# Moving the integer-to-float and half-precision conversions of the set-up phase from GpSimd to ScalarE, with matching reordering of the edge-splitting work and the first summing step

A Trainium2 kernel in raw Bass, reviewed for correctness before it was run.

## The reference

~~~python
import numpy as np
import jax
import jax.numpy as jnp
def _softmax(x, axis=-1):
    return jax.nn.softmax(x, axis=axis)
def _gelu(x):
    return jax.nn.gelu(x, approximate=True)
def _silu(x):
    return jax.nn.silu(x)
def _sigmoid(x):
    return jax.nn.sigmoid(x)
def _layernorm(x, axis=-1, eps=1e-05):
    m = jnp.mean(x, axis=axis, keepdims=True)
    v = jnp.var(x, axis=axis, keepdims=True)
    return (x - m) / jnp.sqrt(v + eps)
def _scatter_add(tgt, idx, src, axis=0):
    return tgt.at[idx].add(src)
def _segment_sum(src, seg, n):
    return jax.ops.segment_sum(src, seg, n)
kernel_name = 'mk_gnn_preln_d1_gnn_r8_056af2'
def setup_inputs(seed: int=0):
    np.random.seed(seed)
    _w = jnp.asarray
    def _rec_inputs():
        import jax
        import jax.numpy as jnp
        _gk = jax.random.key(seed)
        x = -0.000202 + 1 * jax.random.normal(jax.random.fold_in(_gk, 1), (6250, 128), jnp.float32)
        _s = jax.random.randint(jax.random.fold_in(_gk, 2), (50000,), 0, 6250, jnp.int32)
        _d = jax.random.randint(jax.random.fold_in(_gk, 3), (50000,), 0, 6250, jnp.int32)
        _loop = jnp.arange(6250, dtype=jnp.int32)
        src = jnp.concatenate([_s, _d, _loop])
        dst = jnp.concatenate([_d, _s, _loop])
        _o = jnp.argsort(dst, stable=True)
        src = src[_o]
        dst = dst[_o]
        edge_attr_128 = -8.16379e-05 + 0.999858 * jax.random.normal(jax.random.fold_in(_gk, 12), (106250, 128), jnp.float32)
        return (x, src, dst, edge_attr_128)
    x, src, dst, edge_attr_128 = _rec_inputs()
    def _L0_gnn_setup():
        import jax, jax.numpy as jnp
        import numpy as np
        N_NODES = 6250
        N_EDGES = 100000
        NODE_DIM = 128
        EDGE_DIM = 128
        OUT_FEATS = 128
        key = jax.random.key(seed)
        k1, k2, k3, k4, k5, k6 = jax.random.split(key, 6)
        node_features = jax.random.normal(k1, (N_NODES, NODE_DIM), dtype=jnp.float32)
        edge_features = jax.random.normal(k2, (N_EDGES, EDGE_DIM), dtype=jnp.float32)
        src = jax.random.randint(k3, (N_EDGES,), 0, N_NODES, dtype=jnp.int32)
        dst = jax.random.randint(k4, (N_EDGES,), 0, N_NODES, dtype=jnp.int32)
        in_dim = 2 * NODE_DIM + EDGE_DIM
        W = jax.random.normal(k5, (OUT_FEATS, in_dim), dtype=jnp.float32) / np.sqrt(in_dim)
        b = jax.random.normal(k6, (OUT_FEATS,), dtype=jnp.float32) * 0.01
        return {'node_features': node_features, 'edge_features': edge_features, 'src': src, 'dst': dst, 'W': W, 'b': b}
    _L0_gnn_all = _L0_gnn_setup()
    _L0_gnn_in = {k: v for k, v in _L0_gnn_all.items() if k in ('W', 'b')}
    del _L0_gnn_all
    return {'x': x, 'src': src, 'dst': dst, 'edge_attr_128': edge_attr_128, 'L0_gnn_W': _L0_gnn_in['W'], 'L0_gnn_b': _L0_gnn_in['b']}
def reference(x, src, dst, edge_attr_128, L0_gnn_W, L0_gnn_b):
    import jax
    import jax.numpy as jnp
    def _L0_gnn_ref(node_features, edge_features, src, dst, W, b):
        import jax, jax.numpy as jnp
        import numpy as np
        N_NODES = 6250
        N_EDGES = 100000
        NODE_DIM = 128
        EDGE_DIM = 128
        OUT_FEATS = 128
        agg_src = jax.ops.segment_sum(node_features[src], dst, num_segments=N_NODES)
        agg_edge = jax.ops.segment_sum(edge_features, dst, num_segments=N_NODES)
        h = jnp.concatenate([node_features, agg_src, agg_edge], axis=1)
        h = h @ W.T + b
        return jax.nn.relu(h)
    h = jnp.maximum(_layernorm(x, axis=-1), 0.0)
    x = x + _L0_gnn_ref(h, edge_attr_128, src, dst, L0_gnn_W, L0_gnn_b)
    return x
_drawn_inputs = setup_inputs
def setup_inputs(seed=0):
    import zlib
    import numpy as np
    out = dict(_drawn_inputs(seed))
    spreads = {}
    factors = {'L0_gnn_b': 27.172}
    for name, (base, spread) in spreads.items():
        noise = np.random.default_rng([zlib.crc32(name.encode()), seed]).standard_normal(out[name].shape)
        drawn = base * np.exp(spread * noise) if base else spread * noise
        out[name] = jnp.asarray(drawn.astype(out[name].dtype))
    for name, factor in factors.items():
        out[name] = (out[name] * factor).astype(out[name].dtype)
    return out
~~~

## The kernel before

This version passed the check below.

Parts that the change does not touch are left out, as marked.

~~~python
import numpy as np
import concourse.bass as bass
import concourse.mybir as mybir
from concourse.alu_op_type import AluOpType as ALU
from contextlib import ExitStack
F32 = mybir.dt.float32
F16 = mybir.dt.float16
BF16 = mybir.dt.bfloat16
I32 = mybir.dt.int32
ACT = mybir.ActivationFunctionType
AX = mybir.AxisListType.X
P = 128
EPS = 1e-5
LO_SCALE = 2.0 ** 11
def build(nc, x, src, dst, edge_attr, w, b, out):
    nodes, feats = x.shape
    edges = src.shape[0]
    assert feats == P
    K = 5
    BATCH = K * P
    FULL = edges // BATCH
    TAIL = edges - FULL * BATCH
    assert 2 <= TAIL <= P and FULL % 2 == 0
    HALF = FULL // 2
    NB = FULL + 1
    ROWS2 = NB - P
    WIN = 48
    NG_ = 4
    NSEL = 4
    TILES = -(-nodes // P)
    LAST = nodes - (TILES - 1) * P
    CT = 7
    CHUNKS = TILES // CT
    assert TILES == CHUNKS * CT
    HALVES = [(0, 4), (4, CT)]
    HT = 4 * P
    COUNTED = HALF * BATCH
    GN = 10
    CW = TILES * GN
    BODY = 8
    PRE = HALF % BODY
    BODIES = HALF // BODY
    GPS = 4
    SB_STEPS = 4
    SB_GROUPS = GPS * SB_STEPS
    SBN = SB_GROUPS * GN
    GROUPS = BODIES * BODY * GPS
    SBS = GROUPS // SB_GROUPS
    SHIFT = 32
    UROWS = COUNTED // SHIFT
    UC = -(-UROWS // P)
    ULAST = UROWS - (UC - 1) * P
    GH = GROUPS // 2
    BIG = 1.0e6
    assert BODY == 2 * SB_STEPS and CW <= 512 and 2 * SBN <= 512 and PRE == 3
    WIDE = 448
    NWIDE = -(-nodes // WIDE)
    AGG = max(NWIDE * WIDE, nodes + WIN, TILES * P)
    assert AGG % 2 == 0 and CHUNKS == 7
    ctx = ExitStack()
    with ctx:
        def sb(name, shape, dt=F32):
            return ctx.enter_context(nc.sbuf_tensor(name, shape, dt))
        def pb(name):
            return ctx.enter_context(nc.psum_tensor(name, [P, 512], F32))
        def sem(name):
            return ctx.enter_context(nc.semaphore(name))
        h_dram = nc.dram_tensor("h_dram", [nodes, 2 * feats], F16, kind="Internal").ap()
        hx = sb("hx", [P, TILES, P])
        xh = sb("xh", [P, TILES * P])
        h16 = xh[:, :].bitcast(F16).rearrange("p (t a f) -> p t a f", a=2, t=TILES)
        x_again = xh[:, :].rearrange("p (t f) -> p t f", t=TILES)
        agg = sb("agg", [P, 2, AGG])
        w_sb = sb("w_sb", [P, 3, P])
        wT = sb("wT", [P, 3, P])
# ... lines 76 to 130 left out
        COUNTS = TILES * SBN
# ... lines 132 to 232 left out
        ADDS = adds_before(BODIES) + 2 + 1 + 4
        block = ctx.enter_context(nc.Block())
        @block.sync
        def _(sp):
            for o, (a, v) in enumerate(((2, dst), (0, src))):
                sp.dma_start(rows_i[:, a, :], v[0:P * BATCH].rearrange("(n e) -> n e", e=BATCH)).then_inc(s_rows[o], 16)
                sp.dma_start(rows_i[0:ROWS2 - 1, a + 1, :],
                             v[P * BATCH:FULL * BATCH].rearrange("(n e) -> n e", e=BATCH)).then_inc(s_rows[o], 16)
                sp.dma_start(rows_i[ROWS2 - 1:ROWS2, a + 1, 0:TAIL],
                             v[FULL * BATCH:edges].rearrange("(n e) -> n e", n=1)).then_inc(s_rows[o], 16)
                sp.dma_start(rows_i[ROWS2 - 1:ROWS2, a + 1, TAIL:BATCH],
                             v[(FULL - 1) * BATCH + TAIL:FULL * BATCH].rearrange("(n e) -> n e", n=1)).then_inc(s_rows[o], 16)
                if o == 0:
                    for c in range(2, CHUNKS):
                        sp.dma_start(hx[:, c * CT:c * CT + full_tiles(c), :],
                                     node_tiles(x, c * CT, c * CT + full_tiles(c))).then_inc(s_x[c], 16)
                    sp.wait_ge(s_xpad, 1)
                    sp.dma_start(hx[0:LAST, TILES - 1, :], x[(TILES - 1) * P:nodes, :]).then_inc(s_x[CHUNKS - 1], 16)
            sp.dma_start(w_sb[:, :, :].rearrange("o c f -> o (c f)"), w).then_inc(s_w, 16)
            sp.dma_start(b_row[0:1, :], b.rearrange("(o f) -> o f", o=1)).then_inc(s_w, 16)
            sp.wait_ge(s_ffill, 1)
            for a, v in ((1, dst), (0, src)):
                sp.dma_start(uv_i[:, a, 0:UC - 1, :],
                             bass.AP(v.tensor, v.offset, [[SHIFT, P], [SHIFT * P, UC - 1], [1, P]])).then_inc(s_uv, 16)
                sp.dma_start(uv_i[0:ULAST, a, UC - 1, :],
                             bass.AP(v.tensor, v.offset + SHIFT * P * (UC - 1), [[SHIFT, ULAST], [1, P]])).then_inc(s_uv, 16)
            for a, v in ((0, src), (1, dst)):
                sp.dma_start(tail_i[0:TAIL, a:a + 1], v[FULL * BATCH:edges].rearrange("(e o) -> e o", o=1)).then_inc(s_tail_i, 16)
# ... lines 261 to 265 left out
            for c in range(CHUNKS):
                sp.wait_ge(s_lo, c + 1)
                t0, t1 = c * CT, c * CT + full_tiles(c)
                sp.dma_start(node_tiles(h_dram, t0, t1),
                             h16[:, t0:t1, :, :].rearrange("p t a f -> p t (a f)")).then_inc(s_hstored, 16)
            sp.dma_start(h_dram[(TILES - 1) * P:nodes, :],
                         h16[0:LAST, TILES - 1, :, :].rearrange("p a f -> p (a f)")).then_inc(s_hstored, 16)
            for i in range(2, PRE):
                sp.wait_ge(s_eused, i - 1)
# ... lines 275 to 291 left out
            for c in range(CHUNKS):
                for a in range(2):
                    sp.wait_ge(s_fo[a], c + 1)
                t0, t1 = c * CT, c * CT + full_tiles(c)
                sp.dma_start(node_tiles(out, t0, t1), hx[:, t0:t1, :]).then_inc(s_out, 16)
            sp.dma_start(out[(TILES - 1) * P:nodes, :], hx[0:LAST, TILES - 1, :]).then_inc(s_out, 16)
            sp.wait_ge(s_out, 16 * (CHUNKS + 1))
        @block.gpsimd
        def _(pool):
            pool.memset(ident[:, :], 0.0).then_inc(s_zero, 1)
            pool.memset(ones[:, :], 1.0).then_inc(s_const, 1)
            pool.wait_ge(s_zero, 1)
            pool.affine_select(out=ident[:, :], in_=ident[:, :], compare_op=ALU.not_equal, fill=1.0, base=0,
                               pattern=[[-1, P]], channel_multiplier=1).then_inc(s_const, 1)
            pool.iota(iota_i[:, :], pattern=[[1, 512]], base=0, channel_multiplier=0).then_inc(s_iota, 1)
            pool.iota(part_i[:, :], pattern=[[0, 1]], base=0, channel_multiplier=1).then_inc(s_iota, 1)
            pool.memset(ones16[:, :], 1.0).then_inc(s_const, 1)
            pool.memset(ones_bf[:, :], 1.0).then_inc(s_const, 1)
            def zero_sums(q):
                pool.memset(agg[:, q // 2, q % 2 * (AGG // 2):(q % 2 + 1) * (AGG // 2)], 0.0).then_inc(s_const, 1)
            for o, a in enumerate((2, 0)):
                if o:
                    zero_sums(0)
                pool.wait_ge(s_rows[o], 16 * 4)
                for z in range(2):
                    n = (P, ROWS2)[z]
                    pool.tensor_copy(out=rows[0:n, a + z, :], in_=rows_i[0:n, a + z, :]).then_inc(s_rowsf, 1)
            for c in range(CHUNKS):
                pool.wait_ge(s_h, c + 1)
                pool.tensor_copy(out=h16[:, c * CT:(c + 1) * CT, 0, :], in_=hx[:, c * CT:(c + 1) * CT, :]).then_inc(s_hi, 1)
                if c < 3:
                    zero_sums(c + 1)
                else:
                    if c == 3:
                        pool.wait_ge(s_tr, 2)
                    pool.wait_ge(s_half_i, c - 2)
                    pool.tensor_copy(out=parts[:, c - 3, :, :], in_=half_i).then_inc(s_parts, 1)
            def gather(rows_, dest, index, done):
                pool.indirect_dma_start(out=dest, out_offset=None, in_=h_dram,
                                        in_offset=bass.IndirectOffsetOnAxis(ap=index, axis=0)).then_inc(done, 16)
            def gather_batch(slot, done):
                for k in range(K):
                    gather(P, gathered[:, slot, k, :, :].rearrange("p a f -> p (a f)"), idx_now[:, slot, k:k + 1], done)
            pool.wait_ge(s_hstored, 16 * (CHUNKS + 1))
            for i in range(PRE):
                pool.wait_ge(s_idx, i + 1)
                gather_batch(i % NG_, s_gath[i % NG_])
            with pool.Fori(0, BODIES) as m:
                for st in range(BODY):
                    pool.wait_ge(s_idx, step_of(m, st) + 1)
                    pool.sem_inc(s_go, 1)
                    gather_batch((PRE + st) % NG_, s_gath[(PRE + st) % NG_])
            pool.wait_ge(s_tail_i, 32)
            pool.wait_ge(s_step, HALF - NG_ + 1)
            gather(TAIL, gathered[0:TAIL, HALF % NG_, 0, :, :].rearrange("p a f -> p (a f)"), tail_i[0:TAIL, 0:1], s_gtail)
            pool.wait_ge(s_flag, 1)
            flag = pool.value_load(flag_i[0:1, 0:1], min_val=0, max_val=1)
            with pool.If(flag != 0):
                with pool.Fori(0, FULL) as n:
                    pool.wait_ge(s_gidx, n + 1)
                    pool.sem_inc(s_go, 1)
                    gather_batch(0, s_gg)
                pool.wait_ge(s_ga, FULL * NWIDE + 1)
                gather(TAIL, gathered[0:TAIL, 0, 0, :, :].rearrange("p a f -> p (a f)"), tail_i[0:TAIL, 0:1], s_gg)
        @block.scalar
        def _(act):
            for c in range(2):
                act.dma_start(hx[:, c * CT:(c + 1) * CT, :], node_tiles(x, c * CT, (c + 1) * CT)).then_inc(s_x[c], 16)
            def deviation(c):
                t = slice(c * CT, (c + 1) * CT)
                act.wait_ge(s_var, c + 1)
                nc.scalar.activation(std[:, t], mv[:, t, 1], ACT.Sqrt, bias=eps[:, :]).then_inc(s_std, 1)
            def h_of(c):
                act.wait_ge(s_norm, c + 1)
                for t in range(c * CT, (c + 1) * CT):
                    last = nc.scalar.activation(hx[:, t, :], hx[:, t, :], ACT.Relu, bias=shift[:, t:t + 1],
                                                scale=rstd[:, t:t + 1])
                last.then_inc(s_h, 1)
            def low_part(c):
                act.wait_ge(s_rest, c + 1)
                nc.scalar.activation(h16[:, c * CT:(c + 1) * CT, 1, :],
                                     h_rest[:, c % 2, :].rearrange("p (t f) -> p t f", t=CT),
                                     ACT.Copy, scale=LO_SCALE).then_inc(s_lo, 1)
            def copy_hT(c):
                for a, (t0, t1) in enumerate(HALVES):
                    n = (t1 - t0) * P
                    act.wait_ge(s_hT, 2 * c + a + 1)
                    nc.scalar.copy(hT[:, a, 0:n], half[a][:, 0:n]).then_inc(s_hTc, 1)
            def copy_node_part(c):
                act.wait_ge(s_rest, c + 1)
                for a, (t0, t1) in enumerate(HALVES):
                    n = (t1 - t0) * P
                    act.wait_ge(s_u, 2 * c + a + 1)
                    nc.scalar.copy(hx[:, c * CT + t0:c * CT + t1, :].rearrange("p t f -> p (t f)"),
                                   half[a][:, 0:n]).then_inc(s_uc, 1)
            deviation(0)
            for c in range(CHUNKS + 2):
                if c + 1 < CHUNKS:
                    deviation(c + 1)
                if c < CHUNKS:
                    h_of(c)
                if c >= 2:
                    copy_node_part(c - 2)
                if 1 <= c <= CHUNKS:
                    low_part(c - 1)
                if c == 1:
                    act.wait_ge(s_wTp, 1)
                    nc.scalar.copy(wT[:, :, :].rearrange("f c o -> f (c o)"), half[1][:, 0:3 * P]).then_inc(s_wT, 1)
                if 1 <= c <= CHUNKS:
                    copy_hT(c - 1)
                if c == 2:
                    act.wait_ge(s_tr, 2)
                    for bank, (k0, k1) in zip(spread, ((0, 3), (3, K))):
                        nc.scalar.copy(idx[:, k0:k1, :], bank[0][:, 0:(k1 - k0) * NB].rearrange("p (k n) -> p k n", n=NB)
                                       ).then_inc(s_idxc, 1)
            def stage(i, slot):
                nc.scalar.copy(idx_now[:, slot, :],
                               idx[:, :, bass.ds(i + HALF, 1)].rearrange("p k o -> p (k o)")).then_inc(s_idx, 1)
            def half_onehots(i, slot):
                act.wait_ge(s_hot, i + 1)
                nc.scalar.copy(onehot16[:, slot, 0, :, :], onehot[:, slot, 1, :, :])
                nc.scalar.activation(onehot16[:, slot, 1, :, :], onehot[:, slot, 1, :, :], ACT.Copy,
                                     scale=1.0 / LO_SCALE).then_inc(s_hot16, 1)
            act.wait_ge(s_idxc, 2)
            for i in range(PRE + 1):
                stage(i, i % NG_)
            for i in range(PRE):
                half_onehots(i, i % 2)
            def act_step(m, st):
                i, slot = step_of(m, st), st // SB_STEPS
                first_body = isinstance(m, int) and m == 0
                act.wait_ge(s_step, i + 2 - NG_)
                stage(i + 1, (PRE + st + 1) % NG_)
                if st % SB_STEPS == 0 and not first_body:
                    act.wait_ge(s_sums, 2 * m + slot - 1)
                for r in range(GPS):
                    n = GPS * (st % SB_STEPS) + r
                    act.wait_ge(s_cnt, m * (BODY * GPS) + (GPS * st + r + 1))
                    nc.scalar.copy(counts[slot][:, :, n * GN:(n + 1) * GN],
                                   cnt[r % 2][:, 0:CW].rearrange("p (a d) -> p a d", d=GN)).then_inc(s_cntc, 1)
# ... lines 432 to 434 left out
            with act.Fori(1, BODIES) as m:
                for st in range(BODY):
                    act_step(m, st)
            act.wait_ge(s_sums, SBS)
            for c in range(CHUNKS):
                t0, t1 = c * CT, c * CT + full_tiles(c)
                act.dma_start(x_again[:, t0:t1, :], node_tiles(x, t0, t1)).then_inc(s_xagain[c], 16)
            act.dma_start(x_again[0:LAST, TILES - 1, :], x[(TILES - 1) * P:nodes, :]).then_inc(s_xagain[CHUNKS - 1], 16)
            act.wait_ge(s_flag, 1)
            flag = act.value_load(flag_i[0:1, 0:1], min_val=0, max_val=1)
            with act.If(flag != 0):
                with act.Fori(0, FULL) as n:
                    act.wait_ge(s_ga, n * NWIDE + 1)
                    nc.scalar.copy(idx_now[:, 0, :], idx[:, :, bass.ds(n, 1)].rearrange("p k o -> p (k o)")).then_inc(s_gidx, 1)
        @block.vector
        def _(dve):
            steps = [0]
            def then(ins):
                steps[0] += 1
                ins.then_inc(s_dve, 1)
                dve.wait_ge(s_dve, steps[0])
            nc.vector.memset(hx[:, TILES - 1, :], 0.0).then_inc(s_xpad, 1)
            nc.vector.memset(uv_i[:, :, UC - 1, :], 0).then_inc(s_ffill, 1)
            then(nc.vector.memset(eps[:, :], EPS))
            def split_bias():
# ... lines 460 to 471 left out
            def find_windows():
                dve.wait_ge(s_rowsf, 2)
                nr = (P, ROWS2)
                for a in range(2):
                    nc.vector.tensor_reduce(lo[0:nr[a], a:a + 1], rows[0:nr[a], 2 + a, :], AX, ALU.min)
                    last = nc.vector.tensor_reduce(hi[0:nr[a], a:a + 1], rows[0:nr[a], 2 + a, :], AX, ALU.max)
                then(last)
                dve.wait_ge(s_const, 3)
                for a in range(2):
                    nc.vector.tensor_scalar(diag[0:nr[a], a, 0:nr[a]], ident[0:nr[a], 0:nr[a]], lo[0:nr[a], a:a + 1], None,
# ... lines 482 to 488 left out
            def use_windows():
                dve.wait_ge(s_base, 1)
                nc.vector.tensor_copy(base[:, :], half[0][:, 0:NB])
                nc.vector.tensor_copy(base_i[0:1, :], half[0][0:1, 0:NB])
                then(nc.vector.tensor_copy(flag_w[0:1, 0:1], half[0][0:1, NB:NB + 1]))
                dve.wait_ge(s_tr, 1)
                for bank, (k0, k1) in zip(spread, ((0, 3), (3, K))):
                    nc.vector.tensor_tensor(rel[:, k0:k1, :], bank[1][:, 0:(k1 - k0) * NB].rearrange("p (k n) -> p k n", n=NB),
                                            base[:, :].unsqueeze(1).broadcast_to([P, k1 - k0, NB]),
                                            ALU.subtract).then_inc(s_trc, 1)
                dve.wait_ge(s_trc, 2)
                dve.wait_ge(s_tail_i, 32)
                nc.vector.tensor_tensor(tail_rel[0:TAIL, :], tail_i[0:TAIL, 1:2], base[0:TAIL, FULL:NB], ALU.subtract)
                for i in range(2):
                    make_onehot(i, i)
            def find_starts():
                dve.wait_ge(s_uv, 64)
                nc.vector.tensor_copy(row0[:, :], uv_i[:, 1, :, 0])
                nc.vector.tensor_scalar(first[:, :], iota[:, 0:GROUPS], float(GN), None, ALU.mult)
                then(nc.vector.tensor_scalar(part32[:, :], part[:, :], float(SHIFT), None, ALU.mult))
                then(nc.vector.tensor_scalar(beyond[:, :], iota[:, 0:P], part32[:, 0:1],
                                             float(COUNTED - SHIFT * P * (UC - 1)), ALU.add, ALU.is_ge))
                then(nc.vector.scalar_tensor_tensor(out=row0[:, UC - 1:UC], in0=beyond[:, 0:1], scalar=BIG,
                                                    in1=row0[:, UC - 1:UC], op0=ALU.mult, op1=ALU.add))
                for c in range(UC):
                    if c >= 2:
                        dve.wait_ge(s_gtu, c - 1)
                    nc.vector.tensor_scalar(first_gt[:, c % 2, :], first[:, :], row0[:, c:c + 1], None,
                                            ALU.is_gt).then_inc(s_gt, 1)
            def split_edges(n):
                v, o = divmod(n, 2)
                if n == 0:
                    dve.wait_ge(s_uv, 64)
                else:
                    dve.wait_ge(s_parts, n)
                shift_, op = ((7, ALU.arith_shift_right), (P - 1, ALU.bitwise_and))[o]
                nc.vector.tensor_scalar(half_i, uv_i[:, v, :, :], shift_, None, op).then_inc(s_half_i, 1)
            dve.wait_ge(s_iota, 2)
            nc.vector.tensor_copy(iota[:, :], iota_i[:, :])
            nc.vector.tensor_copy(iota16[:, :], iota_i[:, :])
            then(nc.vector.tensor_copy(part[:, :], part_i[:, :]))
            for c in range(CHUNKS + 2):
                if c < CHUNKS:
                    dve.wait_ge(s_x[c], 16 if c < CHUNKS - 1 else 32)
                    for t in range(CT):
                        last = nc.vector.bn_stats(stats[:, t, :], hx[:, c * CT + t, :])
                    then(last)
                    for t in range(CT):
                        last = nc.vector.bn_aggr(mv[:, c * CT + t, :], stats[:, t, :])
                    last.then_inc(s_var, 1)
                    dve.wait_ge(s_var, c + 1)
                if 1 <= c <= CHUNKS:
                    t = slice((c - 1) * CT, c * CT)
                    dve.wait_ge(s_std, c)
                    then(nc.vector.reciprocal(rstd[:, t], std[:, t]))
                    nc.vector.scalar_tensor_tensor(out=shift[:, t], in0=mv[:, t, 0], scalar=-1.0, in1=rstd[:, t],
                                                   op0=ALU.mult, op1=ALU.mult).then_inc(s_norm, 1)
                if c >= 2:
                    n = c - 2
                    dve.wait_ge(s_hi, n + 1)
                    if n >= 2:
                        dve.wait_ge(s_lo, n - 1)
                    nc.vector.scalar_tensor_tensor(
                        out=h_rest[:, n % 2, :].rearrange("p (t f) -> p t f", t=CT),
                        in0=h16[:, n * CT:(n + 1) * CT, 0, :], scalar=-1.0, in1=hx[:, n * CT:(n + 1) * CT, :],
                        op0=ALU.mult, op1=ALU.add).then_inc(s_rest, 1)
                if c == 1:
                    find_windows()
                if c == 2:
                    split_bias()
                    use_windows()
                if 3 <= c < 7:
                    split_edges(c - 3)
                if c == 6:
                    find_starts()
            dve.wait_ge(s_start, 1)
            t_start = t_a[:, :, :].rearrange("p j g -> p (j g)")
            then(nc.vector.tensor_scalar(t_start, sums[0][:, 0:GROUPS], -1.0, 0.0, ALU.add, ALU.max))
            for j in range(2):
                last = nc.vector.tensor_scalar(start[:, j, :], t_start, part[:, 0:1], float(j * P // SHIFT),
                                               ALU.subtract, ALU.add)
            then(last)
            dve.wait_ge(s_parts, 4)
            then(nc.vector.scalar_tensor_tensor(out=parts[:, 2, UC - 1, :], in0=beyond[:, :], scalar=float(P),
                                                in1=parts[:, 2, UC - 1, :], op0=ALU.mult, op1=ALU.add))
            for hh in range(2):
                g = slice(hh * GH, (hh + 1) * GH)
                for c in range(UC):
                    n = hh * UC + c
                    if n >= NSEL:
                        dve.wait_ge(s_selu, n + 1 - NSEL)
                    nc.vector.tensor_scalar(select[:, n % NSEL, :, :], start[:, :, g], float(c * P), None,
                                            ALU.is_equal).then_inc(s_sel, 1)
                dve.wait_ge(s_selu, (hh + 1) * UC)
                tile_, lane_, dhi, dlo = (z[:, 0:2 * GH].rearrange("p (j g) -> p j g", j=2) for z in chosen)
                nc.vector.tensor_copy(lane[:, :, g], lane_)
                nc.vector.tensor_copy(t_b[:, :, :], dlo)
                then(nc.vector.tensor_copy(key[:, :, g], tile_))
                nc.vector.scalar_tensor_tensor(out=t_a[:, :, :], in0=dhi, scalar=float(P), in1=t_b[:, :, :],
                                               op0=ALU.mult, op1=ALU.add).then_inc(s_keyread, 1)
                dve.wait_ge(s_keyread, hh + 1)
                then(nc.vector.tensor_tensor(t_a[:, :, :], t_a[:, :, :],
                                             first[:, g].unsqueeze(1).broadcast_to([P, 2, GH]), ALU.subtract))
# ... lines 592 to 597 left out
                then(nc.vector.scalar_tensor_tensor(out=t_a[:, :, :], in0=t_a[:, :, :], scalar=1.0,
                                                    in1=t_b[:, :, :], op0=ALU.add, op1=ALU.mult))
                nc.vector.tensor_scalar(key[:, :, g], t_a[:, :, :], -1.0, None, ALU.add).then_inc(s_keys, 1)
            dve.wait_ge(s_keys, 2)
            dve.wait_ge(s_total, 1)
            then(nc.vector.tensor_copy(flag_c[0:1, 0:1], half[0][0:1, 0:1]))
            then(nc.vector.tensor_scalar(flag_c[0:1, 0:1], half[0][0:1, 1:2], flag_c[0:1, 0:1], float(COUNTED),
                                         ALU.add, ALU.not_equal))
            then(nc.vector.tensor_tensor(flag_c[0:1, 0:1], flag_c[0:1, 0:1], flag_w[0:1, 0:1], ALU.add))
            nc.vector.tensor_scalar(flag_i[0:1, 0:1], flag_c[0:1, 0:1], 1.0, None, ALU.min).then_inc(s_flag, 1)
            def add_window(n, slot, col, before):
                at = dve.value_load(base_i[0:1, bass.ds(n, 1)], min_val=0, max_val=nodes - 1)
                dve.wait_ge(s_add, before)
                a = 2 if col else 1
                nc.vector.tensor_tensor(agg[:, 0:a, bass.ds(at, WIN)], agg[:, 0:a, bass.ds(at, WIN)],
                                        acc[slot][:, col:col + a * WIN].rearrange("p (a w) -> p a w", a=a),
                                        ALU.add).then_inc(s_add, 1)
            def add_step(i, slot, before):
                dve.wait_ge(s_step, i + 1)
                add_window(i, slot, 0, before)
                add_window(i + HALF, slot, WIN, before + 1)
            def add_superblock(n, slot, before):
                dve.wait_ge(s_sums, n + 1)
                dve.wait_ge(s_add, before)
                at = agg[:, 1, bass.ds(n * SBN, SBN)]
                nc.vector.scalar_tensor_tensor(out=at, in0=sums[slot][:, SBN:2 * SBN], scalar=1.0 / LO_SCALE, in1=at,
                                               op0=ALU.mult, op1=ALU.add).then_inc(s_add, 1)
                dve.wait_ge(s_add, before + 1)
                nc.vector.tensor_tensor(at, at, sums[slot][:, 0:SBN], ALU.add).then_inc(s_add, 1)
            dve.wait_ge(s_const, 8)
            add_step(0, 0, 0)
            make_onehot(2, 0)
            add_step(1, 1, 2)
            def dve_step(m, st):
                i = step_of(m, st)
                first_body = isinstance(m, int) and m == 0
                before = adds_after(m, st - 1)
                if st % SB_STEPS == 0 and not first_body:
                    slot = st // SB_STEPS
                    add_superblock(2 * m + (slot - 2), slot, before)
                    before = before + 2
                for r in range(GPS):
                    g = m * (BODY * GPS) + (GPS * st + r)
                    if not (first_body and st == 0):
                        dve.wait_ge(s_cnt, g + (1 - GPS))
                    for j in range(2):
# ... lines 644 to 663 left out
            nc.vector.tensor_scalar(onehot16[0:TAIL, slot, 1, 0, :], onehot[0:TAIL, slot, 0, 0, :], 1.0 / LO_SCALE,
                                    None, ALU.mult).then_inc(s_hot, 1)
            add_step(HALF - 1, (HALF - 1) % 2, done)
            add_superblock(SBS - 2, SBS % 2, done + 2)
# ... lines 668 to 673 left out
            with dve.If(flag != 0):
                nc.vector.memset(agg[:, :, :], 0.0).then_inc(s_ga, 1)
                def wide_sums(ks, windows, targets):
                    with dve.Fori(0, NWIDE) as j:
# ... lines 678 to 690 left out
                with dve.Fori(0, FULL) as n:
                    dve.wait_ge(s_ga, n * NWIDE + 1)
                    nc.vector.tensor_scalar(left[:, :], rel[:, :, bass.ds(n, 1)].rearrange("p k o -> p (k o)"),
                                            base[:, bass.ds(n, 1)], None, ALU.add).then_inc(s_gl, 1)
                    dve.wait_ge(s_gg, (16 * K) * n + 16 * K)
                    nc.vector.scalar_tensor_tensor(out=whole, in0=gathered[:, 0, :, 1, :], scalar=1.0 / LO_SCALE,
# ... lines 697 to 705 left out
            for c in range(CHUNKS):
                dve.wait_ge(s_xagain[c], 16 if c < CHUNKS - 1 else 32)
                for a, (t0, t1) in enumerate(HALVES):
                    n = (t1 - t0) * P
                    o = hx[:, CT * c + t0:CT * c + t1, :].rearrange("p t f -> p (t f)")
                    xs = x_again[:, CT * c + t0:CT * c + t1, :].rearrange("p t f -> p (t f)")
                    dve.wait_ge(s_fp, 2 * c + a + 1)
                    nc.vector.tensor_tensor(o, o, half[a][:, 0:n], ALU.add).then_inc(s_ft, 1)
                    dve.wait_ge(s_ft, 2 * c + a + 1)
                    nc.vector.scalar_tensor_tensor(out=o, in0=o, scalar=0.0, in1=xs, op0=ALU.max,
                                                   op1=ALU.add).then_inc(s_fo[a], 1)
        @block.tensor
        def _(pe):
            nr = (P, ROWS2)
            pe.wait_ge(s_const, 3)
            for o, v in enumerate((1, 0)):
                pe.wait_ge(s_rowsf, 2 * o + 2)
                for bank, (k0, k1) in zip(spread, ((0, 3), (3, K))):
                    for k in range(k0, k1):
                        for a in range(2):
                            c0 = (k - k0) * NB + a * P
                            last = nc.tensor.transpose(
                                bank[v][:, c0:c0 + nr[a]],
                                rows[0:nr[a], 2 * v + a, :].rearrange("n (p k) -> n k p", k=K)[:, k, :],
                                ident[0:nr[a], 0:nr[a]])
                last.then_inc(s_tr, 1)
                if o == 0:
                    pe.wait_ge(s_diag, 1)
# ... lines 734 to 737 left out
                    nc.tensor.matmul(half[0][:, NB:NB + 1], ones[0:ROWS2, :], wide_span[0:ROWS2, 1:2], start=False,
                                     stop=True).then_inc(s_base, 1)
            pe.wait_ge(s_w, 32)
            for c in range(3):
# ... lines 742 to 745 left out
            pe.wait_ge(s_bparts, 1)
            pe.wait_ge(s_const, 5)
            for c in range(CHUNKS):
                pe.wait_ge(s_h, c + 1)
                for a, (t0, t1) in enumerate(HALVES):
                    if c:
                        pe.wait_ge(s_uc, 2 * c + a - 1)
                    for t in range(t0, t1):
                        last = nc.tensor.transpose(half[a][:, (t - t0) * P:(t - t0 + 1) * P], hx[:, c * CT + t, :],
# ... lines 755 to 767 left out
                if c == 4:
                    pe.wait_ge(s_idxc, 2)
                    pe.wait_ge(s_trc, 2)
                    for c in range(UC):
                        pe.wait_ge(s_gt, c + 1)
                        last = nc.tensor.matmul(sums[0][:, 0:GROUPS], ones16[:, :], first_gt[:, c % 2, :], start=(c == 0),
                                                stop=(c == UC - 1))
                        last.then_inc(s_gtu if c < UC - 1 else s_start, 1)
            def products(out_, rows_, left_, right):
                for k in range(len(left_)):
                    last = nc.tensor.matmul(out_, left_[k][0:rows_], right[k][0:rows_], start=(k == 0),
                                            stop=(k == len(left_) - 1))
                return last
            def by_k(v):
                return [v[:, k, :] for k in range(K)]
            for hh in range(2):
                if hh:
                    pe.wait_ge(s_keyread, 1)
                for c in range(UC):
                    pe.wait_ge(s_sel, hh * UC + c + 1)
                    for v in range(4):
                        last = nc.tensor.matmul(chosen[v][:, 0:2 * GH], parts[:, v, c, :],
                                                select[:, (hh * UC + c) % NSEL, :, :].rearrange("p j g -> p (j g)"),
                                                start=(c == 0), stop=(c == UC - 1))
                    last.then_inc(s_selu, 1)
            pe.wait_ge(s_keys, 2)
            pe.wait_ge(s_uc, 2 * CHUNKS)
            nc.tensor.matmul(half[0][:, 0:2], ones[:, :], seen[:, :], start=True, stop=True).then_inc(s_total, 1)
            def sum_step(i, slot, gslot, fill, gfill):
                pe.wait_ge(s_edge[slot], 16 * fill + 16)
                pe.wait_ge(s_hot, i + 1)
                for g in range(2):
                    last = products(acc[slot][:, g * WIN:(g + 1) * WIN], P, by_k(edge_rows[:, slot, g, :, :]),
                                    by_k(onehot[:, slot, g, :, :]))
                last.then_inc(s_eused, 1)
                pe.wait_ge(s_gath[gslot], (16 * K) * gfill + 16 * K)
                pe.wait_ge(s_hot16, i + 1)
                products(acc[slot][:, 2 * WIN:3 * WIN], P,
                         [gathered[:, gslot, k, a, :] for k in range(K) for a in range(2)],
                         [onehot16[:, slot, a, k, :] for k in range(K) for a in range(2)]).then_inc(s_step, 1)
            for i in range(PRE):
                if i == 2:
                    pe.wait_ge(s_add, 2)
                sum_step(i, i % 2, i % NG_, i // 2, i // NG_)
            pe.wait_ge(s_lo, CHUNKS)
            def sum_superblock(slot, part, a0, a1):
                for a in range(a0, a1):
                    last = nc.tensor.matmul(sums[slot][:, part * SBN:(part + 1) * SBN], h16[:, a, part, :],
                                            counts[slot][:, a, :], start=(a == 0), stop=(a == TILES - 1))
                return last
            QUARTERS = [(0, 0, (TILES + 1) // 2), (0, (TILES + 1) // 2, TILES),
                        (1, 0, (TILES + 1) // 2), (1, (TILES + 1) // 2, TILES)]
            def pe_step(m, st):
                i = step_of(m, st)
                first_body = isinstance(m, int) and m == 0
                def count(groups):
                    for r in groups:
# ... lines 825 to 834 left out
                if later or not first_body:
                    slot = 1 - later
                    if quarter == 0:
                        pe.wait_ge(s_cntc, m * (2 * SB_GROUPS) + SB_GROUPS * later)
                        if not first_body:
                            pe.wait_ge(s_add, adds_after(m, 0) - 2 if later else m * (2 * BODY + 4) - BODY)
                    last = sum_superblock(slot, *QUARTERS[quarter])
                    if quarter == SB_STEPS - 1:
# ... lines 843 to 894 left out
_INS = ["x", "src", "dst", "edge_attr_128", "L0_gnn_W", "L0_gnn_b"]
def kernel(**inputs):
# ... lines 897 to 900 left out
    for name in _INS:
        a = np.ascontiguousarray(inputs[name])
        arrays[f"in_{name}"] = a
        args.append(nc.dram_tensor(f"in_{name}", a.shape, mybir.dt.from_np(a.dtype), kind="ExternalInput").ap())
    shape = inputs["x"].shape
    args.append(nc.dram_tensor("result", shape, F32, kind="ExternalOutput").ap())
# ... lines 907 to 910 left out
~~~

## The change

GpSimd is relieved of the set-up copies: the float copy of the index rows, the fp16 high part of `h`, and the four `parts` planes. ScalarE now makes these between its existing per-chunk activations, and GpSimd clears `agg` with one memset. VectorE splits each edge word into high and low bits in two paired passes, the low bits in place in `uv_i`, with `prepare_starts` run before that overwrite. TensorE runs the first `sum_step` between the two halves of the selection matmuls, to fill the time in which it waits for VectorE.

~~~diff
--- before.py
+++ after.py
@@ -55,9 +55,9 @@
     assert BODY == 2 * SB_STEPS and CW <= 512 and 2 * SBN <= 512 and PRE == 3
     WIDE = 448
     NWIDE = -(-nodes // WIDE)
     AGG = max(NWIDE * WIDE, nodes + WIN, TILES * P)
-    assert AGG % 2 == 0 and CHUNKS == 7
+    assert CHUNKS == 7
     ctx = ExitStack()
     with ctx:
         def sb(name, shape, dt=F32):
             return ctx.enter_context(nc.sbuf_tensor(name, shape, dt))
@@ -306,27 +306,9 @@
             pool.iota(iota_i[:, :], pattern=[[1, 512]], base=0, channel_multiplier=0).then_inc(s_iota, 1)
             pool.iota(part_i[:, :], pattern=[[0, 1]], base=0, channel_multiplier=1).then_inc(s_iota, 1)
             pool.memset(ones16[:, :], 1.0).then_inc(s_const, 1)
             pool.memset(ones_bf[:, :], 1.0).then_inc(s_const, 1)
-            def zero_sums(q):
-                pool.memset(agg[:, q // 2, q % 2 * (AGG // 2):(q % 2 + 1) * (AGG // 2)], 0.0).then_inc(s_const, 1)
-            for o, a in enumerate((2, 0)):
-                if o:
-                    zero_sums(0)
-                pool.wait_ge(s_rows[o], 16 * 4)
-                for z in range(2):
-                    n = (P, ROWS2)[z]
-                    pool.tensor_copy(out=rows[0:n, a + z, :], in_=rows_i[0:n, a + z, :]).then_inc(s_rowsf, 1)
-            for c in range(CHUNKS):
-                pool.wait_ge(s_h, c + 1)
-                pool.tensor_copy(out=h16[:, c * CT:(c + 1) * CT, 0, :], in_=hx[:, c * CT:(c + 1) * CT, :]).then_inc(s_hi, 1)
-                if c < 3:
-                    zero_sums(c + 1)
-                else:
-                    if c == 3:
-                        pool.wait_ge(s_tr, 2)
-                    pool.wait_ge(s_half_i, c - 2)
-                    pool.tensor_copy(out=parts[:, c - 3, :, :], in_=half_i).then_inc(s_parts, 1)
+            pool.memset(agg[:, :, :], 0.0).then_inc(s_const, 1)
             def gather(rows_, dest, index, done):
                 pool.indirect_dma_start(out=dest, out_offset=None, in_=h_dram,
                                         in_offset=bass.IndirectOffsetOnAxis(ap=index, axis=0)).then_inc(done, 16)
             def gather_batch(slot, done):
@@ -356,8 +338,13 @@
         @block.scalar
         def _(act):
             for c in range(2):
                 act.dma_start(hx[:, c * CT:(c + 1) * CT, :], node_tiles(x, c * CT, (c + 1) * CT)).then_inc(s_x[c], 16)
+            def float_rows(o, a):
+                act.wait_ge(s_rows[o], 16 * 4)
+                for z in range(2):
+                    n = (P, ROWS2)[z]
+                    nc.scalar.copy(rows[0:n, a + z, :], rows_i[0:n, a + z, :]).then_inc(s_rowsf, 1)
             def deviation(c):
                 t = slice(c * CT, (c + 1) * CT)
                 act.wait_ge(s_var, c + 1)
                 nc.scalar.activation(std[:, t], mv[:, t, 1], ACT.Sqrt, bias=eps[:, :]).then_inc(s_std, 1)
@@ -366,8 +353,10 @@
                 for t in range(c * CT, (c + 1) * CT):
                     last = nc.scalar.activation(hx[:, t, :], hx[:, t, :], ACT.Relu, bias=shift[:, t:t + 1],
                                                 scale=rstd[:, t:t + 1])
                 last.then_inc(s_h, 1)
+                act.wait_ge(s_h, c + 1)
+                nc.scalar.copy(h16[:, c * CT:(c + 1) * CT, 0, :], hx[:, c * CT:(c + 1) * CT, :]).then_inc(s_hi, 1)
             def low_part(c):
                 act.wait_ge(s_rest, c + 1)
                 nc.scalar.activation(h16[:, c * CT:(c + 1) * CT, 1, :],
                                      h_rest[:, c % 2, :].rearrange("p (t f) -> p t f", t=CT),
@@ -383,8 +372,13 @@
                     n = (t1 - t0) * P
                     act.wait_ge(s_u, 2 * c + a + 1)
                     nc.scalar.copy(hx[:, c * CT + t0:c * CT + t1, :].rearrange("p t f -> p (t f)"),
                                    half[a][:, 0:n]).then_inc(s_uc, 1)
+            def convert_parts(v):
+                for o in range(2):
+                    act.wait_ge(s_half_i, 2 * (1 - v) + o + 1)
+                    nc.scalar.copy(parts[:, 2 * v + o, :, :], (half_i, uv_i[:, v, :, :])[o]).then_inc(s_parts, 1)
+            float_rows(0, 2)
             deviation(0)
             for c in range(CHUNKS + 2):
                 if c + 1 < CHUNKS:
                     deviation(c + 1)
@@ -398,13 +392,17 @@
                     act.wait_ge(s_wTp, 1)
                     nc.scalar.copy(wT[:, :, :].rearrange("f c o -> f (c o)"), half[1][:, 0:3 * P]).then_inc(s_wT, 1)
                 if 1 <= c <= CHUNKS:
                     copy_hT(c - 1)
+                if c == 1:
+                    float_rows(1, 0)
                 if c == 2:
                     act.wait_ge(s_tr, 2)
                     for bank, (k0, k1) in zip(spread, ((0, 3), (3, K))):
                         nc.scalar.copy(idx[:, k0:k1, :], bank[0][:, 0:(k1 - k0) * NB].rearrange("p (k n) -> p k n", n=NB)
                                        ).then_inc(s_idxc, 1)
+                if c in (4, 6):
+                    convert_parts(int(c == 4))
             def stage(i, slot):
                 nc.scalar.copy(idx_now[:, slot, :],
                                idx[:, :, bass.ds(i + HALF, 1)].rearrange("p k o -> p (k o)")).then_inc(s_idx, 1)
             def half_onehots(i, slot):
@@ -500,30 +498,31 @@
                 dve.wait_ge(s_tail_i, 32)
                 nc.vector.tensor_tensor(tail_rel[0:TAIL, :], tail_i[0:TAIL, 1:2], base[0:TAIL, FULL:NB], ALU.subtract)
                 for i in range(2):
                     make_onehot(i, i)
-            def find_starts():
+            def prepare_starts():
                 dve.wait_ge(s_uv, 64)
                 nc.vector.tensor_copy(row0[:, :], uv_i[:, 1, :, 0])
                 nc.vector.tensor_scalar(first[:, :], iota[:, 0:GROUPS], float(GN), None, ALU.mult)
                 then(nc.vector.tensor_scalar(part32[:, :], part[:, :], float(SHIFT), None, ALU.mult))
                 then(nc.vector.tensor_scalar(beyond[:, :], iota[:, 0:P], part32[:, 0:1],
                                              float(COUNTED - SHIFT * P * (UC - 1)), ALU.add, ALU.is_ge))
                 then(nc.vector.scalar_tensor_tensor(out=row0[:, UC - 1:UC], in0=beyond[:, 0:1], scalar=BIG,
                                                     in1=row0[:, UC - 1:UC], op0=ALU.mult, op1=ALU.add))
+            def find_starts():
                 for c in range(UC):
                     if c >= 2:
                         dve.wait_ge(s_gtu, c - 1)
                     nc.vector.tensor_scalar(first_gt[:, c % 2, :], first[:, :], row0[:, c:c + 1], None,
                                             ALU.is_gt).then_inc(s_gt, 1)
-            def split_edges(n):
-                v, o = divmod(n, 2)
-                if n == 0:
-                    dve.wait_ge(s_uv, 64)
-                else:
-                    dve.wait_ge(s_parts, n)
-                shift_, op = ((7, ALU.arith_shift_right), (P - 1, ALU.bitwise_and))[o]
-                nc.vector.tensor_scalar(half_i, uv_i[:, v, :, :], shift_, None, op).then_inc(s_half_i, 1)
+            def split_edges(v):
+                dve.wait_ge(s_uv, 64)
+                if v == 0:
+                    dve.wait_ge(s_parts, 1)
+                nc.vector.tensor_scalar(half_i, uv_i[:, v, :, :], 7, None, ALU.arith_shift_right).then_inc(s_half_i, 1)
+                dve.wait_ge(s_half_i, 3 - 2 * v)
+                nc.vector.tensor_scalar(uv_i[:, v, :, :], uv_i[:, v, :, :], P - 1, None,
+                                        ALU.bitwise_and).then_inc(s_half_i, 1)
             dve.wait_ge(s_iota, 2)
             nc.vector.tensor_copy(iota[:, :], iota_i[:, :])
             nc.vector.tensor_copy(iota16[:, :], iota_i[:, :])
             then(nc.vector.tensor_copy(part[:, :], part_i[:, :]))
@@ -556,10 +555,13 @@
                     find_windows()
                 if c == 2:
                     split_bias()
                     use_windows()
-                if 3 <= c < 7:
-                    split_edges(c - 3)
+                if c == 3:
+                    prepare_starts()
+                    split_edges(1)
+                if c == 5:
+                    split_edges(0)
                 if c == 6:
                     find_starts()
             dve.wait_ge(s_start, 1)
             t_start = t_a[:, :, :].rearrange("p j g -> p (j g)")
@@ -623,9 +625,9 @@
                 nc.vector.scalar_tensor_tensor(out=at, in0=sums[slot][:, SBN:2 * SBN], scalar=1.0 / LO_SCALE, in1=at,
                                                op0=ALU.mult, op1=ALU.add).then_inc(s_add, 1)
                 dve.wait_ge(s_add, before + 1)
                 nc.vector.tensor_tensor(at, at, sums[slot][:, 0:SBN], ALU.add).then_inc(s_add, 1)
-            dve.wait_ge(s_const, 8)
+            dve.wait_ge(s_const, 5)
             add_step(0, 0, 0)
             make_onehot(2, 0)
             add_step(1, 1, 2)
             def dve_step(m, st):
@@ -779,21 +781,8 @@
                                             stop=(k == len(left_) - 1))
                 return last
             def by_k(v):
                 return [v[:, k, :] for k in range(K)]
-            for hh in range(2):
-                if hh:
-                    pe.wait_ge(s_keyread, 1)
-                for c in range(UC):
-                    pe.wait_ge(s_sel, hh * UC + c + 1)
-                    for v in range(4):
-                        last = nc.tensor.matmul(chosen[v][:, 0:2 * GH], parts[:, v, c, :],
-                                                select[:, (hh * UC + c) % NSEL, :, :].rearrange("p j g -> p (j g)"),
-                                                start=(c == 0), stop=(c == UC - 1))
-                    last.then_inc(s_selu, 1)
-            pe.wait_ge(s_keys, 2)
-            pe.wait_ge(s_uc, 2 * CHUNKS)
-            nc.tensor.matmul(half[0][:, 0:2], ones[:, :], seen[:, :], start=True, stop=True).then_inc(s_total, 1)
             def sum_step(i, slot, gslot, fill, gfill):
                 pe.wait_ge(s_edge[slot], 16 * fill + 16)
                 pe.wait_ge(s_hot, i + 1)
                 for g in range(2):
@@ -804,9 +793,23 @@
                 pe.wait_ge(s_hot16, i + 1)
                 products(acc[slot][:, 2 * WIN:3 * WIN], P,
                          [gathered[:, gslot, k, a, :] for k in range(K) for a in range(2)],
                          [onehot16[:, slot, a, k, :] for k in range(K) for a in range(2)]).then_inc(s_step, 1)
-            for i in range(PRE):
+            for hh in range(2):
+                if hh:
+                    sum_step(0, 0, 0, 0, 0)
+                    pe.wait_ge(s_keyread, 1)
+                for c in range(UC):
+                    pe.wait_ge(s_sel, hh * UC + c + 1)
+                    for v in range(4):
+                        last = nc.tensor.matmul(chosen[v][:, 0:2 * GH], parts[:, v, c, :],
+                                                select[:, (hh * UC + c) % NSEL, :, :].rearrange("p j g -> p (j g)"),
+                                                start=(c == 0), stop=(c == UC - 1))
+                    last.then_inc(s_selu, 1)
+            pe.wait_ge(s_keys, 2)
+            pe.wait_ge(s_uc, 2 * CHUNKS)
+            nc.tensor.matmul(half[0][:, 0:2], ones[:, :], seen[:, :], start=True, stop=True).then_inc(s_total, 1)
+            for i in range(1, PRE):
                 if i == 2:
                     pe.wait_ge(s_add, 2)
                 sum_step(i, i % 2, i % NG_, i // 2, i // NG_)
             pe.wait_ge(s_lo, CHUNKS)
~~~

## The check

The check is the build for the chip, then a run in the instruction-level simulator with its race detector on. The run must end, and the outputs must be finite and agree with the reference within bounds. The ways it can end:

A. it passes
B. a data race: two accesses to the same memory (SBUF, PSUM or DRAM) that nothing orders, a PSUM bank conflict among them
C. a semaphore race: a wait that different increments can meet, or an increment or clear that is not ordered with a wait and can change what the wait sees
D. deadlock or hang: instructions wait on each other for ever, whether the build finds the cycle, the simulator stops, or the run times out
E. NaN or inf turns up in an output or on the way
F. wrong values: finite, but they differ from the reference by more than the check allows
G. a read of memory that was never written or still holds another tile's data, or an access out of bounds
H. the build refuses the kernel: no space, an operand or instruction that the hardware rules do not allow, or a check of the builder such as low-precision accumulation
I. the chip stops the program with an error

## The review, before the run

The largest risk is the order of waits on ScalarE. Work that GpSimd ran independently now sits in ScalarE's in-order stream, among waits on TensorE.

**`s_rowsf`, ScalarE to TensorE and VectorE.** The only increments are now in `float_rows`, two per call. `float_rows(0, 2)` runs before the loop and brings the count to 2. `float_rows(1, 0)` brings it to 4, at `c == 1`, placed after `copy_hT(c - 1)`.

TensorE begins with `for o, v in enumerate((1, 0)): pe.wait_ge(s_rowsf, 2 * o + 2)`. At `o = 0` it needs 2, which arrives. It transposes the dst rows, waits `s_diag` and posts `s_base`. At `o = 1` it needs 4.

ScalarE's order up to that point:
- `float_rows(0, 2)` and `deviation(0)`.
- `c = 0`: `deviation(1)`, `h_of(0)`.
- `c = 1`: `deviation(2)`, `h_of(1)`, `low_part(0)`, then `act.wait_ge(s_wTp, 1)`, then `copy_hT(0)` waiting `s_hT` 1, and only then `float_rows(1, 0)`.

`s_wTp` reports the weight transposes into `half[1]`. TensorE can issue these only after `pe.wait_ge(s_w, 32)`, which stands after the whole `o` loop. `s_hT` comes later still, in the chunk loop after `s_bparts` and `s_const` 5.

So TensorE waits for `s_rowsf` 4 from ScalarE, while ScalarE waits for `s_wTp` from TensorE. Even if the omitted lines posted `s_wTp` earlier, `copy_hT(0)` would close the same cycle.

The other engines do not break it:
- VectorE supplies `s_norm` 2, `s_var` 3 and `s_rest` 1 by `c = 2`, so ScalarE does reach the `s_wTp` wait. VectorE then stops at `c = 4` on `s_std` 4, because `deviation(3)` belongs to ScalarE's `c = 2`.
- GpSimd stops at `s_hstored`.
- SP stops in its `s_lo` loop.

In the old version GpSimd made both row copies waiting only on the row DMAs, so `s_rowsf` reached 4 without ScalarE.

**`s_const`.** Ones, ident, `ones16`, `ones_bf` and one `agg` memset give 5. VectorE's wait went from 8 to 5, and TensorE's wait of 5 is met. Safe.

**`h16` high part.** `h_of` waits `s_h` `c + 1` before reading `hx`, and `s_hi` gates VectorE's `h_rest`. Safe.

**`half_i` and `uv_i`.** `split_edges(1)` posts `s_half_i` 1 and 2, and `split_edges(0)` posts 3 and 4. `convert_parts(1)` waits 1 and 2; `convert_parts(0)` waits 3 and 4. The second write of `half_i` waits `s_parts` 1, and the in-place mask waits 1 or 3. `prepare_starts` reads `row0` before the mask. Plane numbers `2 * v + o` match the old ones, and `s_parts` ends at 4. `parts` is written after ScalarE's own `s_tr` 2 wait at `c == 2`.

**VectorE `c = 5` against ScalarE `c = 4`, and TensorE's `s_gt` block after chunk 4.** These would order properly, since VectorE's `c = 6` needs nothing from ScalarE's `c = 6`.

**Hoisted `sum_step(0, ...)`.** Its slots and counts are those of the old `i = 0`, and the later loop starts at 1. It precedes `pe.wait_ge(s_keyread, 1)`, so it is safe only if `acc[0]` shares no bank with `chosen`. That allocation is among the omitted lines.

**Aliases.** If `half_i` shares bytes with the src part of `rows_i`, VectorE's `s_hi` wait no longer proves those rows were read, because `s_hi` 2 now precedes `float_rows(1, 0)`. This is a lesser doubt, and its allocation is not shown either.

**Numerics.** Node and edge numbers stay below 2^24, so ScalarE's fp32 copies are exact. The conversions of the index rows and of the `parts` planes do not change value.

The place that deserves the least trust is `float_rows(1, 0)` behind `s_wTp` and `copy_hT(0)`.

A 2%, B 4%, C 1%, D 91%, E 0%, F 1%, G 0.5%, H 0.5%, I 0%.

Forecast: D

## The result

The version deadlocked.

~~~text
DeadlockException: Deadlock detected!
simulate(): machine quiescent with 45 timeline(s) still parked — deadlock:
  core 0 I-1258: parked on SemWait { wait: SyncWait { sync_type: semaphore, id: 124, ant_name: Some("std_ready"), wait_mode: sem_ge_imm, wait_value: Some(4), wait_reg: None }, receive_overhead_ns: 7 }
  core 0 I-1260: parked on DeviceAcquire { device: Engine { engine: DVE, component: WAIT_STAGE }, role: OTHER, parts: DeviceParts { mask: 65535, mode: 0 } }
  core 0 I-1262: parked on DeviceAcquire { device: Engine { engine: DVE, component: WAIT_STAGE }, role: OTHER, parts: DeviceParts { mask: 65535, mode: 0 } }
  core 0 I-242: parked on SemWait { wait: SyncWait { sync_type: semaphore, id: 130, ant_name: Some("h_stored"), wait_mode: sem_ge_imm, wait_value: Some(128), wait_reg: None }, receive_overhead_ns: 8 }
  core 0 I-3372: parked on DeviceAcquire { device: Engine { engine: PE, component: WAIT_STAGE }, role: OTHER, parts: DeviceParts { mask: 65535, mode: 0 } }
  core 0 I-3372: parked on SemWait { wait: SyncWait { sync_type: semaphore, id: 116, ant_name: Some("rows_as_float"), wait_mode: sem_ge_imm, wait_value: Some(4), wait_reg: None }, receive_overhead_ns: 29 }
  core 0 I-3373: parked on DeviceAcquire { device: Engine { engine: PE, component: WAIT_STAGE }, role: OTHER, parts: DeviceParts { mask: 65535, mode: 0 } }
  core 0 I-3374: parked on DeviceAcquire { device: Engine { engine: PE, component: WAIT_STAGE }, role: OTHER, parts: DeviceParts { mask: 65535, mode: 0 } }
  core 0 I-3375: parked on DeviceAcquire { device: Engine { engine: PE, component: WAIT_STAGE }, role: OTHER, parts: DeviceParts { mask: 65535, mode: 0 } }
  core 0 I-3376: parked on DeviceAcquire { device: Engine { engine: PE, component: WAIT_STAGE }, role: OTHER, parts: DeviceParts { mask: 65535, mode: 0 } }
  core 0 I-3377: parked on DeviceAcquire { device: Engine { engine: PE, component: WAIT_STAGE }, role: OTHER, parts: DeviceParts { mask: 65535, mode: 0 } }
  core 0 I-3378: parked on DeviceAcquire { device: Engine { engine: PE, component: WAIT_STAGE }, role: OTHER, parts: DeviceParts { mask: 65535, mode: 0 } }
  core 0 I-3379: parked on DeviceAcquire { device: Engine { engine: PE, component: WAIT_STAGE }, role: OTHER, parts: DeviceParts { mask: 65535, mode: 0 } }
  core 0 I-3385: parked on DeviceAcquire { device: Engine { engine: PE, component: WAIT_STAGE
~~~

## The repair

A later version passed the same check. Against the failing version:

~~~diff
--- before.py
+++ after.py
@@ -383,24 +383,23 @@
                 if c + 1 < CHUNKS:
                     deviation(c + 1)
                 if c < CHUNKS:
                     h_of(c)
                 if c >= 2:
                     copy_node_part(c - 2)
                 if 1 <= c <= CHUNKS:
                     low_part(c - 1)
                 if c == 1:
+                    float_rows(1, 0)
                     act.wait_ge(s_wTp, 1)
                     nc.scalar.copy(wT[:, :, :].rearrange("f c o -> f (c o)"), half[1][:, 0:3 * P]).then_inc(s_wT, 1)
                 if 1 <= c <= CHUNKS:
                     copy_hT(c - 1)
-                if c == 1:
-                    float_rows(1, 0)
                 if c == 2:
                     act.wait_ge(s_tr, 2)
                     for bank, (k0, k1) in zip(spread, ((0, 3), (3, K))):
                         nc.scalar.copy(idx[:, k0:k1, :], bank[0][:, 0:(k1 - k0) * NB].rearrange("p (k n) -> p k n", n=NB)
                                        ).then_inc(s_idxc, 1)
                 if c in (4, 6):
                     convert_parts(int(c == 4))
             def stage(i, slot):
                 nc.scalar.copy(idx_now[:, slot, :],
~~~

## Which parts matter

Each of these was run through the same check:

- only the part of the repair at lines 392 to 392 (from `act.wait_ge(s_wTp, 1)`) of the failing version: passed the check
- only the part of the repair at lines 396 to 397 (from `if c == 1:`) of the failing version: deadlocked, as before

## Why

The fault is the place of the second row conversion in ScalarE's stream. In the loop's trip `c == 1`, the order of the code is:
- `act.wait_ge(s_wTp, 1)`
- the copy into `wT`
- `copy_hT(c - 1)`
- `if c == 1: float_rows(1, 0)`

`s_rowsf` is now posted only by `float_rows`, two increments a call. `float_rows(0, 2)` before the loop brings it to 2. The call at `c == 1` would bring it to 4.

TensorE's stream begins, after `pe.wait_ge(s_const, 3)`, with the loop `for o, v in enumerate((1, 0)):` and its `pe.wait_ge(s_rowsf, 2 * o + 2)`. At `o = 0` it needs 2 and passes. At `o = 1` it needs 4. Only after this loop come `pe.wait_ge(s_w, 32)` and the weight transposes, and later the chunk loop that feeds `s_hT`. The line that posts `s_wTp` is left out, but it must come after the `o` loop if it belongs with the weight transposes.

So the two positions close a cycle:
- ScalarE stands at `act.wait_ge(s_wTp, 1)`, before its increments 3 and 4 of `s_rowsf`.
- TensorE stands at the wait for 4, before it can serve that wait.
- `copy_hT(0)`, which also precedes the call, would block in the same way, since `s_hT` comes from TensorE's chunk loop.

The message agrees, if the semaphore names are matched to the code by their values:
- `rows_as_float` at 4 is TensorE's wait at `o = 1`.
- `std_ready` at 4 is VectorE's `dve.wait_ge(s_std, c)` at its `c = 4`. `deviation(0)`, `deviation(1)` and `deviation(2)` give 3, and `deviation(3)` belongs to ScalarE's `c = 2`, which is never reached.
- `h_stored` at 128 is GpSimd's `16 * (CHUNKS + 1)`. It needs all the stores, and those wait on ScalarE's `s_lo`.

These last two waiters are consequences and not members of the cycle. The text breaks off before any ScalarE entry, so the exact instruction at which ScalarE stood comes from code order.

The repair puts `float_rows(1, 0)` before `act.wait_ge(s_wTp, 1)`. The waits ahead of it are then `s_var` 3, `s_norm` 2 and `s_rest` 1 from VectorE, none of which needs TensorE in the printed code, `s_rows[0]` and `s_rows[1]` from SP's loads, and ScalarE's own `s_h`. `s_rowsf` reaches 4, TensorE leaves the `o` loop, and the weight transposes can follow.

The runs of parts decide which lines matter. The inserted call alone passed, with the later call still in place. The conversion then runs twice and `s_rowsf` ends at 6, which the `wait_ge` waits tolerate. The second write of `rows` comes after `copy_hT(0)` has waited for `s_hT`, and TensorE posts that only after it has issued its transposes of `rows`.

Deleting the later call alone deadlocked as before, since `s_rowsf` then stays at 2. The deletion is therefore tidying, and the insertion is a real cure of the order.

The rest of the change stayed as it was in the passing versions: the `parts` conversions, the in-place mask, the hoisted `sum_step` and the `s_const` count. None of it causes this deadlock.

## On a chip

It should hang on a chip as well: each engine runs its own instruction stream, the streams meet only through semaphores, and the instructions that would raise `s_rowsf` to 4 stand behind waits that TensorE must serve first. The Trainium skill's page "Debugging Trainium Hangs" lists an unsatisfiable set of semaphore waits as a cause of kernel hangs. No chip run is shown.

## The review in hindsight

The review was right in both letter and cause. The deciding step was to list ScalarE's instructions up to the second `float_rows` and set them beside TensorE's: "TensorE waits for `s_rowsf` 4 from ScalarE, while ScalarE waits for `s_wTp` from TensorE." It also saw that `copy_hT(0)` would close the same cycle if the omitted lines posted `s_wTp` early.

It named VectorE's stop at `s_std` 4 and GpSimd's stop at `s_hstored`, and both appear in the message. The stop of SP in its `s_lo` loop does not appear in the printed part of the message, which breaks off.

The two lesser doubts, a bank shared by `acc[0]` and `chosen` and bytes shared by `half_i` and `rows_i`, did not show up. The versions with the call moved, or added ahead of the waits, kept that code and passed with the race detector on.

## What to carry to other kernels

When a conversion moves from one engine's queue to another, list every wait that now stands before its semaphore increment in the new queue. For each one, find the engine that posts it and check that this engine does not first wait, directly or through another engine, for the moved increment. In this kernel one call placed behind the `s_wTp` wait and the two `s_hT` waits of `copy_hT(0)` in ScalarE's stream stopped the whole machine, and adding the call before them was enough to pass. Waiters named in a deadlock message may lie outside the cycle, so compare code order on both engines before choosing which line to move.
